# A change to a kernel

A Trainium2 kernel in raw Bass. Each change is traced through the code before it is run; then its result is given, and at the end why.

## The inputs

From the reference program:

~~~python
kernel_name = 'mk_metaformer_d1_conv_nhwc256_r2_0e5ce5'
~~~

The reference program's inputs, by name, type and shape:

~~~text
x: float32 [1, 192, 192, 128]
L0_conv_l_pair: float32 [1, 192, 192, 128]
L0_conv_protein_pair: float32 [1, 192, 192, 128]
L0_conv_inter_pair: float32 [1, 192, 192, 128]
L0_conv_z_mask: float32 [1, 192, 192]
L0_conv_ln_g: float32 [128]
L0_conv_ln_b: float32 [128]
L0_conv_lnc_g: float32 [64]
L0_conv_lnc_b: float32 [64]
L0_conv_Wg1: float32 [128, 64]
L0_conv_bg1: float32 [64]
L0_conv_Wg2: float32 [128, 64]
L0_conv_bg2: float32 [64]
L0_conv_Wg3: float32 [128, 64]
L0_conv_bg3: float32 [64]
L0_conv_W1: float32 [128, 64]
L0_conv_b1: float32 [64]
L0_conv_W2: float32 [128, 64]
L0_conv_b2: float32 [64]
L0_conv_W3: float32 [128, 64]
L0_conv_b3: float32 [64]
L0_conv_Wend: float32 [128, 128]
L0_conv_bend: float32 [128]
L0_conv_Wsum: float32 [64, 128]
L0_conv_bsum: float32 [128]
L0_ffn_Wr: float32 [128, 8]
L0_ffn_br: float32 [8]
L0_ffn_W1: float32 [8, 128, 256]
L0_ffn_b1: float32 [8, 256]
L0_ffn_W2: float32 [8, 256, 128]
L0_ffn_b2: float32 [8, 128]
L0_ffn_gamma: float32 [128]
L0_ffn_beta: float32 [128]
~~~

## The kernel

This version passes the check below. Parts that the changes do not touch are left out, as marked.

~~~python
from contextlib import ExitStack
import concourse.bass as bass
from concourse import mybir
F32 = mybir.dt.float32
F32R = mybir.dt.float32r
I32 = mybir.dt.int32
ALU = mybir.AluOpType
ACT = mybir.ActivationFunctionType
AX = mybir.AxisListType
P = 128
N = 192
CH = 128
HID = 64
BLOCK_A = 16
HALF_A = BLOCK_A // 2
NBLK = N // BLOCK_A
# ... lines 17 to 24 left out
FF = 256
NCHUNK = 2 * FF // P
# ... lines 27 to 31 left out
def need(eng, sem, value):
    if isinstance(value, int) and value <= 0:
        return
    eng.wait_ge(sem, value)
# ... lines 36 to 57 left out
def ln_step(nc, dve, step, stepped, before, stats, work, channels, mulv, addv, rstd, shift, plus=0.0):
# ... lines 59 to 67 left out
    elif step == 2:
        ins = v.scalar_tensor_tensor(sq, diff, 0.25 * mulv, diff, ALU.mult, ALU.mult)
    elif step == 3:
        ins = v.scalar_tensor_tensor(var, m2, mulv / channels, sq, ALU.mult, ALU.add)
# ... lines 72 to 75 left out
    elif step == 6:
        ins = v.tensor_scalar(y.bitcast(I32), t.bitcast(I32), -1.0, float(RSQRT_MAGIC), ALU.mult, ALU.add)
    elif step < 16:
        if step % 3 == 1:
            ins = v.tensor_tensor(t, y, y, ALU.mult)
        elif step % 3 == 2:
            ins = v.scalar_tensor_tensor(t, t, -0.5, var, ALU.mult, ALU.mult)
        else:
            ins = v.scalar_tensor_tensor(y, t, 1.5, y, ALU.add, ALU.mult)
    else:
        ins = v.scalar_tensor_tensor(shift, mean2, -0.5, y, ALU.mult, ALU.mult)
    ins.then_inc(stepped, 1)
def setup_parts(nc, d, s, ctx, ps):
    sb = lambda name, shape, dt=F32: ctx.enter_context(nc.sbuf_tensor(name, shape, dt))
    sem = lambda name: ctx.enter_context(nc.semaphore(name))
# ... lines 91 to 103 left out
    gate_order = ((0, "W1", "b1"), (64, "W2", "b2"), (128, "W3", "b3"),
# ... lines 105 to 116 left out
    loads += [(s[k][:], row(d[k]).broadcast_to([P, CH])) for k in ("gamma", "beta")]
# ... lines 118 to 132 left out
    def vector(dve):
# ... lines 134 to 139 left out
        v.tensor_scalar(fold[:], zeros[:], ln_b[:, 0:1], 1.0 / CH, ALU.add, ALU.mult).then_inc(folds_made, 1)
        v.tensor_scalar(foldc[:], zeros[0:HID, :], lnc_b[0:HID, 0:1], 1.0 / HID, ALU.add, ALU.mult).then_inc(folds_made, 1)
        chain.link(v.tensor_scalar(bias_row[:, 0:512], bias_row[:, 0:512], 1.0 / CH, None, ALU.mult))
        v.tensor_scalar(bias_row[:, 512:640], bias_row[:, 512:640], 1.0 / HID, None, ALU.mult).then_inc(folds_made, 1)
        dve.wait_ge(folded, 1)
        v.scalar_tensor_tensor(s["w_all"][:], w_raw[:], ln_g[:, 0:1], ps[:, 0, :], ALU.mult, ALU.add)
        dve.wait_ge(folded, 2)
        for h in range(2):
            half = slice(HID * h, HID * h + HID)
            v.scalar_tensor_tensor(s["ws2"][half, CH * h:CH * h + CH], ws_raw[half, :], lnc_g[half, 0:1],
                                   ps[half, 1, 0:CH], ALU.mult, ALU.add)
# ... lines 151 to 205 left out
def project_phase(nc, d, s):
    with ExitStack() as ctx:
        sb = lambda name, shape, dt=F32: ctx.enter_context(nc.sbuf_tensor(name, shape, dt))
        sem = lambda name: ctx.enter_context(nc.semaphore(name))
# ... lines 210 to 234 left out
        def ahead(G, step, last):
            if G + step < NG_A:
                return G + step, GROUPS_A[G + step]
            return None if last else (G + step, GROUPS_A[G + step - NG_A])
# ... lines 239 to 244 left out
        def loops(eng, body):
            body(0, False)
            with eng.Fori(1, NBLK - 1) as n:
                body(n, False)
            body(NBLK - 1, True)
        @block.sync
        def _(sp):
# ... lines 252 to 260 left out
            def body(n, last):
                for i in range(len(PASSES)):
                    if not last:
# ... lines 264 to 274 left out
                    else:
                        if last:
                            load_operands(N - BLOCK_A, N, NBLK)
# ... lines 278 to 281 left out
            with sp.Fori(1, NBLK - 1) as n:
                body(n, False)
            load_operands(0, N - BLOCK_A, NBLK - 1)
            body(NBLK - 1, True)
            for i in range(3):
                sp.wait_ge(stored[i], 48 * NBLK)
            sp.wait_ge(stored[3], 16 * NBLK)
        def norm(wait, engine_op, sem_out, n, G, which, last):
            if ahead(G, 3, last) is None:
                return
            count, (i, g, t0, size) = ahead(G, 3, last)
# ... lines 293 to 298 left out
        def _(act):
            def op(x, r, b):
                return nc.scalar.activation(x, x, ACT.Identity, bias=b, scale=r)
            def copy_turned(n, count, grp):
                i, g, t0, size = grp
                act.wait_ge(turned, NG_A * n + count + 1)
                need(act, projected, NG_A * n + count - 1)
                nc.scalar.copy(xT[:, count % 2, 0:size * P], psT[:, count % 2, 0:size * P]).then_inc(copied, 1)
            def body(n, last):
                for G, (i, g, t0, size) in enumerate(GROUPS_A):
                    norm(act.wait_ge, op, normed_act, n, G, act_tiles, last)
                    nxt = ahead(G, 1, last)
                    if nxt:
                        copy_turned(n, *nxt)
# ... lines 313 to 318 left out
                    need(act, multiplied, NG_A * n + G - 1)
# ... lines 320 to 324 left out
            copy_turned(0, 0, GROUPS_A[0])
            loops(act, body)
        @block.gpsimd
        def _(pool):
            def op(x, r, b):
                return nc.gpsimd.tensor_scalar(x, x, r, b, ALU.mult, ALU.add)
            def wait(sem, value):
                wait_by_event(pool, sem, value, pool_passed)
            def times_ab3(n, g):
                if g == 0:
                    need(pool, stored[3], 16 * n)
                pool.wait_ge(multiplied, NG_A * n + AT_IP + g + 1)
                tiles = slice(4 * g, 4 * g + 4)
                nc.gpsimd.tensor_tensor(q_out[:, tiles, :], ip_prod[:, g % 4, :].rearrange("p (t c) -> p t c", t=4),
                                        ab3[:, tiles, :], ALU.mult).then_inc(q_made, 1)
            def body(n, last):
                for G, (i, g, t0, size) in enumerate(GROUPS_A):
                    norm(wait, op, normed_pool, n, G, pool_tiles, last)
                    if i == 0:
# ... lines 344 to 346 left out
                        nc.gpsimd.tensor_tensor(gates, gates, zm, ALU.mult).then_inc(masked, 1)
                    if i == 3 and g >= 2:
                        times_ab3(n, g - 2)
                    if i == 0 and g < 2 and not (isinstance(n, int) and n == 0):
# ... lines 351 to 355 left out
            loops(pool, body)
            for g in (QG - 2, QG - 1):
                times_ab3(NBLK - 1, g)
        @block.tensor
        def _(pe):
# ... lines 361 to 364 left out
            def turn(n, count, grp):
# ... lines 366 to 368 left out
                need(pe, copied, NG_A * n + count - 1)
# ... lines 370 to 372 left out
            def body(n, last):
                for G, (i, g, t0, size) in enumerate(GROUPS_A):
                    nxt = ahead(G, 1, last)
                    if nxt:
                        turn(n, *nxt)
                    pe.wait_ge(copied, NG_A * n + G + 1)
                    need(pe, multiplied, NG_A * n + G - 2)
# ... lines 380 to 385 left out
            loops(pe, body)
        @block.vector
        def _(dve):
# ... lines 389 to 398 left out
            def coef_step(n, i, step):
                before = steps * (NP * n + i)
                mulv, addv = (1.0 + EPS5, EPS5 * EPS6) if i == 0 else (1.0, EPS5)
                if step == 0:
                    dve.wait_ge(statted, NP * n + i + 1)
                    if i == 0:
                        need(dve, turned, NG_A * (n - 1) + PASS_END[0])
# ... lines 406 to 414 left out
            def body(n, last):
                for G, (i, g, t0, size) in enumerate(GROUPS_A):
                    coefs, tiles = COEFS_A[G], STATS_A[G]
                    for k in range(max(len(coefs), len(tiles))):
                        if k < len(coefs) and not (last and coefs[k][1]):
                            coef_step(n + coefs[k][1], coefs[k][0], coefs[k][2])
                        if k < len(tiles) and not (last and tiles[k][1]):
# ... lines 422 to 426 left out
                    if g == 0 and i < 3:
                        need(dve, stored[i], 48 * n)
                    if i == 0 and g % 2 == 0:
                        need(dve, q_made, QG * (n - 1) + g // 2 + 1)
                    if i == 3:
                        need(dve, q_made, QG * n + g - 3)
# ... lines 433 to 436 left out
                    if i == 0:
                        z = psZ[:, G % 3, :, :]
                        gate = gate.rearrange("p (t c) -> p t c", t=size)
                        v.tensor_tensor(out, z[:, :, 0:2 * HID].rearrange("p t (g c) -> p t g c", c=CC),
                                        gate[:, :, 0:2 * HID].rearrange("p t (g c) -> p t g c", c=CC), ALU.mult)
                        v.tensor_tensor(ab3[:, t0:t0 + size, :], z[:, :, 2 * HID:3 * HID], gate[:, :, 2 * HID:3 * HID],
                                        ALU.mult).then_inc(multiplied, 1)
                    else:
                        z = psZ[:, G % 3, 0, :].rearrange("p (t c) -> p t c", t=size)[:, :, 0:HID]
                        gate = gate[:, 0:size * HID].rearrange("p (t c) -> p t c", t=size)
                        if i < 3:
                            v.tensor_tensor(out, z.rearrange("p t (g c) -> p t g c", c=CC),
                                            gate.rearrange("p t (g c) -> p t g c", c=CC), ALU.mult).then_inc(multiplied, 1)
                        else:
                            prod = ip_prod[:, g % 4, :].rearrange("p (t c) -> p t c", t=size)
                            v.tensor_tensor(prod, z, gate, ALU.mult).then_inc(multiplied, 1)
# ... lines 453 to 457 left out
            loops(dve, body)
# ... lines 459 to 468 left out
def triangle_phase(nc, d, s):
    with ExitStack() as ctx:
        sb = lambda name, shape, dt=F32: ctx.enter_context(nc.sbuf_tensor(name, shape, dt))
        sem = lambda name: ctx.enter_context(nc.semaphore(name))
# ... lines 473 to 480 left out
        def loops(eng, body):
            body(0, False)
            with eng.Fori(1, NCG // 2 - 1) as m:
                body(m, False)
            body(NCG // 2 - 1, True)
        @block.sync
        def _(sp):
            def body(m, last):
                for par in range(2):
                    g = 2 * m + par
                    need(sp, summed, CC * (g - 2) + CC if not isinstance(m, int) or m > 0 else 0)
                    if isinstance(m, int) and g == 0:
# ... lines 493 to 495 left out
            loops(sp, body)
# ... lines 497 to 503 left out
        def _(pe):
            ident = s["ident"]
            def turn(m, par, c):
# ... lines 507 to 509 left out
                need(pe, copied, 2 * CC * m + C - 1)
# ... lines 511 to 515 left out
            def body(m, last):
                for C in range(2 * CC):
# ... lines 518 to 520 left out
                    elif not last:
                        turn(m + 1, 0, 0)
                    pe.wait_ge(copied, 2 * CC * m + C + 1)
                    need(pe, taken, 2 * CC * m + C - 3)
# ... lines 525 to 536 left out
            loops(pe, body)
        @block.scalar
        def _(act):
            def body(m, last):
                for C in range(2 * CC):
                    par, c = divmod(C, CC)
                    act.wait_ge(turned, 2 * CC * m + C + 1)
                    need(act, summed, 2 * CC * m + C - 1)
                    nc.scalar.copy(ab1T[:, C % 2, :], psT[:, C % 2, 0:N])
                    nc.scalar.copy(sta_high[par][0:64, :, c], psT[0:64, C % 2, N:2 * N]).then_inc(copied, 1)
            loops(act, body)
        @block.vector
        def _(dve):
            tri = s["tri"][:].rearrange("p (n u) c -> p n u c", u=TPB)
            def body(m, last):
# ... lines 552 to 559 left out
            loops(dve, body)
# ... lines 561 to 563 left out
def mix_phase(nc, d, s):
    with ExitStack() as ctx:
        sb = lambda name, shape, dt=F32: ctx.enter_context(nc.sbuf_tensor(name, shape, dt))
        sem = lambda name: ctx.enter_context(nc.semaphore(name))
# ... lines 568 to 592 left out
        def loops(eng, slot, tail=0):
            for par in range(2):
                for j in range(PAIRS):
                    slot(0, par, j)
            with eng.Fori(1, NBLK // 2 - PEELED) as m:
                for par in range(2):
                    for j in range(PAIRS):
                        slot(m, par, j)
            for m in range(NBLK // 2 - PEELED, NBLK // 2):
                for par in range(2):
                    for j in range(PAIRS):
                        slot(m, par, j)
            for j in range(tail):
                slot(NBLK // 2, j // PAIRS, j % PAIRS)
        def there(m, par):
            return not isinstance(m, int) or 0 <= 2 * m + par < NBLK
# ... lines 609 to 616 left out
        def to_add(m, par, j):
            if isinstance(m, int) and (m, par) == (0, 0):
# ... lines 619 to 622 left out
        def _(sp):
# ... lines 624 to 626 left out
            def slot(m, par, j):
# ... lines 628 to 640 left out
            loops(sp, slot)
            for par in range(2):
                for k in range(len(CHUNKS)):
                    sp.wait_ge(stored[par][k], 16 * NBLK // 2)
        def norm_x(wait, op, sem_out, m, par, j, which):
# ... lines 646 to 651 left out
            if not isinstance(m, int) or PAIRS * n + j > 3:
# ... lines 653 to 655 left out
        def norm_tri(eng, op, sem_out, m, par, j, which):
# ... lines 657 to 659 left out
            need(eng, turned, PAIRS * n + j - 3)
# ... lines 661 to 663 left out
        def _(act):
            def op(out, x, r, b):
                return nc.scalar.activation(out, x, ACT.Identity, bias=b, scale=r)
            def copy_turned(m, par, j):
                c = PAIRS * (2 * m + par) + j
                act.wait_ge(turned, c + 1)
                need(act, tri_projected, c - 1)
                nc.scalar.copy(xT[:, j % 2, :], psT[:, j % 2, 0:3 * P]).then_inc(copied, 1)
            def slot(m, par, j):
                c = PAIRS * (2 * m + par) + j
                three, one = after(m, par, j, 3), after(m, par, j, 1)
                if three:
                    norm_x(act.wait_ge, op, normed_act, *three, 0)
                    norm_tri(act, op, tri_normed_act, *three, 0)
                if one:
                    copy_turned(*one)
                act.wait_ge(projected, c + 1)
                need(act, y_made, c - 1)
# ... lines 682 to 686 left out
            copy_turned(0, 0, 0)
            loops(act, slot)
        @block.gpsimd
        def _(pool):
            def op(out, x, r, b):
                return nc.gpsimd.tensor_scalar(out, x, r, b, ALU.mult, ALU.add)
# ... lines 693 to 700 left out
            def slot(m, par, j):
                n = 2 * m + par
                three = after(m, par, j, 3)
                if three:
                    norm_x(wait, op, normed_pool, *three, 1)
# ... lines 706 to 709 left out
                if 2 * j == CHUNKS[k][0]:
                    need(pool, stored[par][k], 16 * m)
                if not isinstance(m, int) or m > 0:
# ... lines 713 to 719 left out
            loops(pool, slot)
        @block.tensor
        def _(pe):
            w_end = s["w_all"][:, 6 * HID:6 * HID + CH]
            def turn(m, par, j):
# ... lines 725 to 727 left out
                need(pe, copied, c - 1)
# ... lines 729 to 734 left out
            def slot(m, par, j):
                n = 2 * m + par
                c = PAIRS * n + j
                if there(m, par):
                    one = after(m, par, j, 1)
                    if one:
                        turn(*one)
                    pe.wait_ge(copied, c + 1)
                    need(pe, gated, c - 1)
# ... lines 744 to 747 left out
                    need(pe, y_made, c - 1)
# ... lines 749 to 763 left out
            loops(pe, slot, PAIRS + ROUTE_FROM)
        @block.vector
        def _(dve):
# ... lines 767 to 771 left out
            def op(out, x, r, b):
                return v.tensor_scalar(out, x, r, b, ALU.mult, ALU.add)
# ... lines 774 to 780 left out
            def coef_step_t(m, par, step):
# ... lines 782 to 791 left out
                else:
                    dve.wait_ge(stepped_t, before + LN_STEPS + 1)
                    zm = s["mask"][:, bass.ds(TPB * n, TPB)].unsqueeze(1).broadcast_to([P, 2, TPB])
                    v.tensor_tensor(now, now, zm, ALU.mult).then_inc(coefst_ready, 1)
# ... lines 796 to 802 left out
            def coef_step_x2(m, par, step):
                n = 2 * m + par
                before = LN_STEPS * n
                if step == 0:
                    dve.wait_ge(statted_x, n + 1)
                    need(dve, routed, PAIRS * (n - 1) + 1)
# ... lines 809 to 813 left out
            def slot(m, par, j):
                n = 2 * m + par
                now, ahead, behind = there(m, par), there(*next_block(m, par)), there(*last_block(m, par))
                three = after(m, par, j, 3)
                first_t, per_t = (6, 7) if isinstance(m, int) and (m, par) == (0, 0) else (0, 4)
                first_x, per_x = 5, 4
                for part in range(max(per_t, per_x)):
# ... lines 821 to 824 left out
                    if part == 0 and three:
                        norm_tri(dve, op, tri_normed, *three, 1)
                    if part == 1 and now:
# ... lines 828 to 832 left out
                        need(dve, x2_made, c - 1)
                        v.tensor_tensor(y[:, j % 2], psW[:, j % 2, 0:2 * CH].rearrange("p (t c) -> p t c", t=2),
                                        gate[:, j % 2], ALU.mult).then_inc(y_made, 1)
# ... lines 836 to 850 left out
            loops(dve, slot, ROUTE_FROM)
# ... lines 852 to 855 left out
def route_phase(nc, d, s):
    with ExitStack() as ctx:
        sb = lambda name, shape, dt=F32: ctx.enter_context(nc.sbuf_tensor(name, shape, dt))
        sem = lambda name: ctx.enter_context(nc.semaphore(name))
# ... lines 860 to 871 left out
        w2_raw, b2_raw = sb("w2_raw", [P, NCHUNK, CH]), sb("b2_raw", [1, 2, CH])
        b2_row, b1_rows = sb("b2_row", [1, CH]), sb("b1_rows", [NCHUNK, P])
# ... lines 874 to 906 left out
        def _(pe):
# ... lines 908 to 920 left out
            nc.tensor.transpose(ps[:, 0, 0:NCHUNK], b1_rows[:], s["ident"][0:NCHUNK, 0:NCHUNK]).then_inc(b1_turned, 1)
# ... lines 922 to 924 left out
        def _(act):
            act.wait_ge(max_made, 1)
            nc.scalar.activation(vec[:, 0], ps[0:1, 1, 0:E], ACT.Exp, bias=scal[:, 0:1], accum_out=scal[:, 1:2]).then_inc(own_a, 1)
            act.wait_ge(probs_ready, 1)
            nc.scalar.activation(vec[:, 3], vec[:, 2], ACT.Exp, bias=scal[:, 3:4], accum_out=scal[:, 4:5]).then_inc(own_a, 1)
# ... lines 930 to 932 left out
        def _(dve):
# ... lines 934 to 938 left out
            v.tensor_scalar(mean[:], s["psR"][0:1, 0:CH], 1.0 / TOKENS, None, ALU.mult).then_inc(mean_made, 1)
# ... lines 940 to 943 left out
            v.tensor_scalar(scal[:, 0:1], scal[:, 2:3], -1.0, None, ALU.mult).then_inc(max_made, 1)
            dve.wait_ge(own_a, 1)
            L(v.reciprocal(scal[:, 7:8], scal[:, 1:2]))
            L(v.tensor_scalar(vec[:, 1], vec[:, 0], scal[:, 7:8], None, ALU.mult))
            L(v.tensor_scalar(vec[:, 2], vec[:, 1], CAPACITY / TOKENS, None, ALU.min))
            L(v.reduce_max(scal[:, 2:3], vec[:, 2], AX.X))
            v.tensor_scalar(scal[:, 3:4], scal[:, 2:3], -1.0, None, ALU.mult).then_inc(probs_ready, 1)
# ... lines 951 to 955 left out
            L(v.tensor_tensor(sq[:, 1], sq[:, 1], below, ALU.mult))
# ... lines 957 to 962 left out
            L(v.tensor_tensor(pick_v[:], pick[:], vec[:, 5].unsqueeze(1).broadcast_to([1, 2, E]), ALU.mult))
# ... lines 964 to 967 left out
            L(v.tensor_scalar(vec[:, 6], vec[:, 3], scal[:, 8:9], None, ALU.mult))
            L(v.tensor_tensor(pick_v[:], pick[:], vec[:, 6].unsqueeze(1).broadcast_to([1, 2, E]), ALU.mult))
# ... lines 970 to 974 left out
            v.tensor_tensor(w_pair[:, 1:2], scal[:, 6:7], w_pair[:, 0:1], ALU.mult).then_inc(weights_made, 1)
# ... lines 976 to 978 left out
            L(v.tensor_scalar(b2_raw[:, 1, :], b2_raw[:, 1, :], w_col[0:1, 1:2], None, ALU.mult))
            v.scalar_tensor_tensor(b2_row[:], b2_raw[:, 0, :], w_col[0:1, 0:1], b2_raw[:, 1, :], ALU.mult, ALU.add).then_inc(b2_made, 1)
            for k in range(2):
                half = slice(k * FF // P, (k + 1) * FF // P)
                v.tensor_scalar(s["w2"][:, half, :], w2_raw[:, half, :], w_col[:, k:k + 1], None, ALU.mult)
# ... lines 984 to 988 left out
            v.tensor_copy(s["b1"][:], ps[:, 0, 0:NCHUNK])
GROUPS_D = TPB // 4
def ffn_phase(nc, d, s):
    with ExitStack() as ctx:
        sb = lambda name, shape, dt=F32: ctx.enter_context(nc.sbuf_tensor(name, shape, dt))
        sem = lambda name: ctx.enter_context(nc.semaphore(name))
        G4 = 4 * CH
        x2 = s["x2"]
        x2b, vv, o_buf = sb("x2_beta", [P, TPB, CH]), sb("ffn_sum", [P, TPB, CH]), sb("out_buf", [P, TPB, CH])
        xh, xb, u = sb("xh_d", [P, 2, 4, CH]), sb("xh_b2", [P, 2, 4, CH]), sb("u_d", [P, 2, 4, CH])
        xT_high, xT_low = sb("xT_high", [P, 2, G4], F32R), sb("xT_low", [P, 2, G4], F32R)
        hT = sb("hT", [P, 2, NCHUNK, G4])
        stats, work, coef = sb("stats_d", [P, 2, 4, 6]), sb("work_d", [P, 6, 4]), sb("coef_d", [P, 2, 2, 4])
        psT = ctx.enter_context(nc.psum_tensor("psT_d", [P, 2, 512], F32))
        psH = ctx.enter_context(nc.psum_tensor("psH_d", [P, NCHUNK, 512], F32))
        psY = ctx.enter_context(nc.psum_tensor("psY_d", [P, 2, 512], F32))
        loaded, stored = s["x2_loaded"], [sem(f"stored_out_{i}") for i in range(len(CHUNKS))]
        normed, turned, copied, raised, gelued, lowered = (sem(f"{k}_d") for k in ("normed", "turned", "copied", "raised", "gelued", "lowered"))
        xb_made, x2b_made, v_made, u_made, scaled, final = (
            sem(k) for k in ("xb_made", "x2b_made", "v_made", "u_made", "scaled", "final"))
        split = sem("split_d")
        statted, stepped = sem("statted_d"), sem("coef_stepped_d")
        block = ctx.enter_context(nc.Block())
        NG = GROUPS_D
        def loops(eng, slot, tail=0):
            for n in range(2):
                for g in range(NG):
                    slot(n, g, False)
            with eng.Fori(2, NBLK - 1) as n:
                for g in range(NG):
                    slot(n, g, False)
            for g in range(NG):
                slot(NBLK - 1, g, True)
            for g in range(tail):
                slot(NBLK, g, True)
        def back(n, g, k):
            if g >= k:
                return (n, g - k) if not isinstance(n, int) or n < NBLK else None
            return None if isinstance(n, int) and n == 0 else (n - 1, g - k + NG)
        def following(n, g, last, k=1):
            if g + k < NG:
                return (n, g + k) if not isinstance(n, int) or n < NBLK else None
            return None if last else (n + 1, g + k - NG)
        @block.sync
        def _(sp):
            def store(m, k):
                lo, hi = CHUNKS[k]
                sp.wait_ge(final, NG * m + hi // 4)
                if hi <= LOW:
                    sp.dma_start(d["out"][bass.ds(BLOCK_A * m + lo, hi - lo), 0:P, :].rearrange("a b c -> b a c"),
                                 o_buf[:, lo:hi, :]).then_inc(stored[k], 16)
                else:
                    for h in range(2):
                        sp.dma_start(d["out"][bass.ds(BLOCK_A * m + HALF_A * h, HALF_A), P:N, :].rearrange("a b c -> b a c"),
                                     o_buf[64 * h:64 * h + 64, lo:hi, :]).then_inc(stored[k], 16)
            def slot(n, g, last):
                if g % 2 == 0:
                    return
                if g == NG - 1:
                    store(n, 0)
                elif not isinstance(n, int) or n > 0:
                    store(n - 1, g // 2 + 1)
                if not last:
                    sp.wait_ge(normed, NG * n + g + 1)
                    sp.wait_ge(x2b_made, NG * n + g + 1)
                    load_x2(sp, d, s, n + 1, g // 2)
            loops(sp, slot)
            store(NBLK - 1, 1)
            store(NBLK - 1, 2)
            for k in range(len(CHUNKS)):
                sp.wait_ge(stored[k], 16 * CHUNK_DMAS[k] * NBLK)
        @block.scalar
        def _(act):
            def copy_turned(n, g):
                act.wait_ge(turned, NG * n + g + 1)
                need(act, raised, NCHUNK * (NG * n + g - 1))
                nc.scalar.copy(xT_high[:, g % 2, :], psT[:, g % 2, :]).then_inc(copied, 1)
            def scale_v(n, g):
                act.wait_ge(stepped, LN_STEPS * (NG * n + g + 1))
                need(act, final, NG * n + g - 1)
                for i in range(4):
                    ins = nc.scalar.activation(u[:, g % 2, i, :], vv[:, 4 * g + i, :], ACT.Identity,
# ... lines 1071 to 1089 stand in the diff
        def _(pe):
            def turn(n, g):
                pe.wait_ge(normed, NG * n + g + 1)
                need(pe, split, NG * n + g - 1)
                for i in range(4):
                    ins = nc.tensor.transpose(psT[:, g % 2, i * P:i * P + P], xh[:, g % 2, i, :], s["ident"][:])
                ins.then_inc(turned, 1)
            def slot(n, g, last):
                pe.wait_ge(copied, NG * n + g + 1)
                pe.wait_ge(split, NG * n + g + 1)
                for f in range(NCHUNK):
                    need(pe, gelued, NCHUNK * (NG * n + g - 1) + f + 1)
                    high, low = (s[w][:, f * P:f * P + P] for w in ("w1_high", "w1_low"))
                    nc.tensor.matmul(psH[:, f, :], high, xT_high[:, g % 2, :], start=True, stop=False)
                    nc.tensor.matmul(psH[:, f, :], high, xT_low[:, g % 2, :], start=False, stop=False)
                    nc.tensor.matmul(psH[:, f, :], low, xT_high[:, g % 2, :], start=False, stop=True).then_inc(raised, 1)
                nxt = following(n, g, last)
                if nxt:
                    turn(*nxt)
                need(pe, v_made, NG * n + g - 1)
                for i in range(4):
                    for f in range(NCHUNK):
                        if i == 0:
                            pe.wait_ge(gelued, NCHUNK * (NG * n + g) + f + 1)
                        ins = nc.tensor.matmul(psY[:, g % 2, i * CH:i * CH + CH], hT[:, g % 2, f, i * P:i * P + P],
                                               s["w2"][:, f, :], start=(f == 0), stop=(f == NCHUNK - 1))
                ins.then_inc(lowered, 1)
            turn(0, 0)
            loops(pe, slot)
        @block.gpsimd
        def _(pool):
# ... lines 1121 to 1126 stand in the diff
                    need(pool, v_made, NG * n + g - 1)
                    nc.gpsimd.tensor_tensor(xb[:, g % 2], xh[:, g % 2], spread(s["b2"][:]), ALU.add).then_inc(xb_made, 1)
                    if 4 * g == CHUNKS[k][0]:
                        pool.wait_ge(loaded[k], 16 * (n + 1))
# ... lines 1131 to 1142 stand in the diff
            def norm(n, g, i):
                t = 4 * g + i
                if i == 0:
                    k = CHUNK_OF[t]
                    if t == CHUNKS[k][0]:
                        dve.wait_ge(loaded[k], 16 * (n + 1))
                    need(dve, turned, NG * n + g - 1)
                    need(dve, xb_made, NG * n + g - 1)
                r, b = (s["coef_2"][:, q, bass.ds(TPB * n + t, 1)] for q in range(2))
                ins = v.tensor_scalar(xh[:, g % 2, i, :], x2[:, t, :], r, b, ALU.mult, ALU.add)
                if i == 3:
                    ins.then_inc(normed, 1)
            def split_low(n, g):
                dve.wait_ge(copied, NG * n + g + 1)
                need(dve, raised, NCHUNK * (NG * n + g - 1))
                v.tensor_tensor(xT_low[:, g % 2, :], psT[:, g % 2, :], xT_high[:, g % 2, :].bitcast(F32), ALU.subtract
                                ).then_inc(split, 1)
            def stats_of(n, g, i):
                if i == 0:
                    dve.wait_ge(v_made, NG * n + g + 1)
                ins = v.bn_stats(stats[:, g % 2, i, :], vv[:, 4 * g + i, :])
                if i == 3:
                    ins.then_inc(statted, 1)
            def coef_step(n, g, step):
                before = LN_STEPS * (NG * n + g)
                if step == 0:
                    dve.wait_ge(statted, NG * n + g + 1)
                    need(dve, stepped, before)
                ln_step(nc, dve, step, stepped, before, stats[:, g % 2], work, CH, 1.0, EPS5, coef[:, g % 2, 0, :], coef[:, g % 2, 1, :])
            def finish(n, g):
                k = CHUNK_OF[4 * g]
                dve.wait_ge(scaled, NG * n + g + 1)
                if 4 * g == CHUNKS[k][0]:
                    need(dve, stored[k], 16 * CHUNK_DMAS[k] * n)
# ... lines 1177 to 1183 stand in the diff
                        coef_step(*two, step)
                    if step < 4 and nxt2:
# ... lines 1186 to 1195 stand in the diff
                    v.tensor_tensor(vv[:, 4 * g:4 * g + 4, :], psY[:, g % 2, :].rearrange("p (t c) -> p t c", t=4), xb[:, g % 2],
                                    ALU.add).then_inc(v_made, 1)
            for g in range(2):
# ... lines 1199 to 1205 stand in the diff
    d = dict(x=grid(x), lp=grid(l_pair), pp=grid(protein_pair), ip=grid(inter_pair), zm=z_mask.rearrange("o a b -> (o a) b"),
             ln_g=ln_g, ln_b=ln_b, lnc_g=lnc_g, lnc_b=lnc_b, Wg1=Wg1, bg1=bg1, Wg2=Wg2, bg2=bg2, Wg3=Wg3, bg3=bg3,
             W1=W1, b1=b1, W2=W2, b2=b2, W3=W3, b3=b3, Wend=Wend, bend=bend, Wsum=Wsum, bsum=bsum,
             Wr=Wr, br=br, W1e=W1e, b1e=b1e, W2e=W2e, b2e=b2e, gamma=gamma, beta=beta, out=grid(out))
    scratch = lambda name, shape: nc.dram_tensor(name, shape, F32, kind="Internal").ap()
    d["s_ab"] = scratch("scratch_ab", (N, 2 * NCG, N * CC))
    d["s_pp"] = scratch("scratch_pp", (N, NCG, N * CC))
    d["s_lp"] = scratch("scratch_lp", (N, NCG, N * CC))
    d["s_q"] = scratch("scratch_q", (NBLK, P, TPB * HID))
    d["s_x2"] = scratch("scratch_x2", (NBLK, P, TPB * CH))
    with ExitStack() as ctx:
        s = {}
        for name, shape in (("ident", [P, P]), ("ones", [P, P]), ("w_all", [P, 6 * HID + CH]), ("ws2", [P, 2 * CH]),
                            ("mask", [P, NBLK * TPB]), ("coef_x", [P, 2, NBLK * TPB]), ("coef_2", [P, 2, NBLK * TPB]),
                            ("w1", [P, 2 * FF]), ("w2", [P, NCHUNK, CH]), ("b1", [P, NCHUNK]), ("b2", [P, CH]),
                            ("gamma", [P, CH]), ("beta", [P, CH])):
            s[name] = ctx.enter_context(nc.sbuf_tensor(name, shape, F32))
        for name in ("w1_high", "w1_low"):
            s[name] = ctx.enter_context(nc.sbuf_tensor(name, [P, 2 * FF], F32R))
        s["x2"] = ctx.enter_context(nc.sbuf_tensor("x2_d", [P, TPB, CH], F32))
        s["x2_loaded"] = [ctx.enter_context(nc.semaphore(f"loaded_d_{k}")) for k in range(len(CHUNKS))]
        chunk_sems = lambda name: [ctx.enter_context(nc.semaphore(f"{name}_{k}")) for k in range(len(CHUNKS))]
        s["loaded_q"], s["loaded_x"] = chunk_sems("loaded_qc"), [chunk_sems(f"loaded_xc{par}") for par in range(2)]
        s["operands_loaded"] = [ctx.enter_context(nc.semaphore(f"loaded_{k}")) for k in ("even", "odd")]
        s["shared"] = ctx.enter_context(nc.sbuf_tensor("shared", [P, len(OPERANDS), N, CC], F32))
        s["operands"] = {name: s["shared"][:, k] for k, name in enumerate(OPERANDS)}
        project_phase(nc, d, s)
        with nc.sbuf_tensor("tri", [P, NBLK * TPB, HID], F32) as tri:
            s["tri"] = tri
            triangle_phase(nc, d, s)
            with nc.psum_tensor("psR", [P, 512], F32) as psR:
                s["psR"] = psR
                mix_phase(nc, d, s)
                route_phase(nc, d, s)
        ffn_phase(nc, d, s)
_CONV = ['l_pair', 'protein_pair', 'inter_pair', 'z_mask', 'ln_g', 'ln_b', 'lnc_g', 'lnc_b', 'Wg1', 'bg1', 'Wg2', 'bg2',
         'Wg3', 'bg3', 'W1', 'b1', 'W2', 'b2', 'W3', 'b3', 'Wend', 'bend', 'Wsum', 'bsum']
_FFN = ['Wr', 'br', 'W1', 'b1', 'W2', 'b2', 'gamma', 'beta']
_INS = ['x'] + ['L0_conv_' + n for n in _CONV] + ['L0_ffn_' + n for n in _FFN]
def kernel(**inputs):
    import numpy as _np
    import concourse.bacc as _bacc
    from concourse import mybir as _mybir
    from concourse.bass_utils import run_bass_kernel_spmd as _run
    nc = _bacc.Bacc("TRN2", target_bir_lowering=False, num_devices=1)
    arrays, args = {}, []
    for name in _INS:
        a = _np.ascontiguousarray(inputs[name])
        arrays[f"in_{name}_dram"] = a
        args.append(nc.dram_tensor(f"in_{name}_dram", a.shape, _mybir.dt.from_np(a.dtype), kind="ExternalInput").ap())
    out = nc.dram_tensor("out_0_dram", (1, N, N, CH), F32, kind="ExternalOutput").ap()
    metaformer_kernel(nc, *args, out)
    r = _run(nc, [arrays], core_ids=[0])
    return r.results[0]["out_0_dram"]
~~~

## The check

Each version is built for the chip and then run in the instruction-level simulator with its race detector on. The run must end, and the outputs must be finite and agree with the reference within bounds. A version can fail by a data race, a semaphore race, a deadlock, NaN or inf, wrong values, a read of memory that it has not written, or a refusal by the build. The simulator fills memory that was never written with NaN and refuses most reads of bytes that still belong to an earlier tile. The race detector takes semaphore waits and drains, with what follows from them, as order. Queue order serves between TensorE's matmuls and transposes, except in the row-tile case below; on another engine it does not order a compute instruction's write after an earlier compute instruction's read, whatever the distance. It also counts as data races, when nothing orders them, two engines on one PSUM bank and 32-partition quadrant, reads included; two matmuls from different row tiles of one tiling mode into one bank and quadrant; and two Pool instructions in which different Q7 cores both read or both write the same 16 partitions, the cores being counted from each operand's start partition. A wait on an engine's compute instruction covers its earlier compute instructions. Most reads of SBUF or PSUM bytes last written under another tensor's name are refused, padding included.

## Change 1, to the kernel above

~~~diff
--- before.py
+++ after.py
@@ -1071,19 +1071,17 @@
                                                bias=coef[:, g % 2, 1, i:i + 1], scale=coef[:, g % 2, 0, i:i + 1])
                 ins.then_inc(u_made, 1)
             def slot(n, g, last):
-                three = back(n, g, 3)
+                if not (isinstance(n, int) and n == NBLK):
+                    for f in range(NCHUNK):
+                        act.wait_ge(raised, NCHUNK * (NG * n + g) + f + 1)
+                        if f == 0:
+                            need(act, lowered, NG * n + g - 1)
+                        nc.scalar.activation(hT[:, g % 2, f, :], psH[:, f, :], ACT.Gelu, bias=s["b1"][:, f:f + 1]).then_inc(gelued, 1)
+                nxt, three = following(n, g, last), back(n, g, 3)
+                if nxt:
+                    copy_turned(*nxt)
                 if three:
                     scale_v(*three)
-                if isinstance(n, int) and n == NBLK:
-                    return
-                for f in range(NCHUNK):
-                    act.wait_ge(raised, NCHUNK * (NG * n + g) + f + 1)
-                    if f == 0:
-                        need(act, lowered, NG * n + g - 1)
-                    nc.scalar.activation(hT[:, g % 2, f, :], psH[:, f, :], ACT.Gelu, bias=s["b1"][:, f:f + 1]).then_inc(gelued, 1)
-                nxt = following(n, g, last)
-                if nxt:
-                    copy_turned(*nxt)
             copy_turned(0, 0)
             loops(act, slot, 3)
         @block.tensor
@@ -1121,6 +1119,11 @@
             def spread(row):
                 return row.unsqueeze(1).broadcast_to([P, 4, CH])
             def slot(n, g, last):
+                four = back(n, g, 4)
+                if four:
+                    m, h = four
+                    pool.wait_ge(u_made, NG * m + h + 1)
+                    nc.gpsimd.tensor_tensor(u[:, h % 2], u[:, h % 2], spread(s["gamma"][:]), ALU.mult).then_inc(scaled, 1)
                 if not (isinstance(n, int) and n == NBLK):
                     k = CHUNK_OF[4 * g]
                     pool.wait_ge(normed, NG * n + g + 1)
@@ -1131,12 +1134,7 @@
                     need(pool, final, NG * (n - 1) + g + 1)
                     nc.gpsimd.tensor_tensor(x2b[:, 4 * g:4 * g + 4, :], x2[:, 4 * g:4 * g + 4, :], spread(s["beta"][:]),
                                             ALU.add).then_inc(x2b_made, 1)
-                three = back(n, g, 3)
-                if three:
-                    m, h = three
-                    pool.wait_ge(u_made, NG * m + h + 1)
-                    nc.gpsimd.tensor_tensor(u[:, h % 2], u[:, h % 2], spread(s["gamma"][:]), ALU.mult).then_inc(scaled, 1)
-            loops(pool, slot, 3)
+            loops(pool, slot, 4)
         @block.vector
         def _(dve):
             v = nc.vector
@@ -1177,7 +1175,7 @@
                 tiles = slice(4 * g, 4 * g + 4)
                 v.tensor_tensor(o_buf[:, tiles, :], u[:, g % 2], x2b[:, tiles, :], ALU.add).then_inc(final, 1)
             def slot(n, g, last):
-                one, two, three = (back(n, g, k) for k in (1, 2, 3))
+                one, two, four = (back(n, g, k) for k in (1, 2, 4))
                 nxt, nxt2 = following(n, g, last), following(n, g, last, 2)
                 for step in range(LN_STEPS):
                     if two:
@@ -1186,10 +1184,10 @@
                         norm(*nxt2, step)
                     if 4 <= step < 8 and one:
                         stats_of(*one, step - 4)
-                    if step == 9 and nxt:
+                    if step == 8 and four:
+                        finish(*four)
+                    if step == 11 and nxt:
                         split_low(*nxt)
-                    if step == 13 and three:
-                        finish(*three)
                 if not (isinstance(n, int) and n == NBLK):
                     dve.wait_ge(lowered, NG * n + g + 1)
                     dve.wait_ge(xb_made, NG * n + g + 1)
@@ -1199,7 +1197,7 @@
                 for i in range(4):
                     norm(0, g, i)
             split_low(0, 0)
-            loops(dve, slot, 3)
+            loops(dve, slot, 4)
 def metaformer_kernel(nc, x, l_pair, protein_pair, inter_pair, z_mask, ln_g, ln_b, lnc_g, lnc_b, Wg1, bg1, Wg2, bg2,
                       Wg3, bg3, W1, b1, W2, b2, W3, b3, Wend, bend, Wsum, bsum, Wr, br, W1e, b1e, W2e, b2e, gamma, beta, out):
     grid = lambda ap: ap.rearrange("o a b c -> (o a) b c")
~~~

### Trace

1. Hunks, in the diff's order.
- ACT `slot`: the Gelu loop (`psH`, `hT`, `raised`, `lowered`, `gelued`) and `copy_turned` (`psT`, `xT_high`) now precede `scale_v(*three)` (`vv`, `coef`, `u`, `u_made`).
- Pool `slot`: the multiply of `u` by gamma goes from group back 3 at the slot's end to back 4 at its start (`u_made`, `scaled`); the tail goes from 3 to 4.
- DVE `slot`: `finish` goes from back 3 at step 13 to back 4 at step 8 (`scaled`, `u`, `x2b`, `o_buf`, `final`); `split_low` goes from step 9 to step 11 (`psT`, `xT_low`, `split`).
- DVE tail: 3 to 4.

Below, s is the global group or slot number, NG*n+g. `BLOCK_A = 16` rows of 192 over 128 partitions give 24 tiles, so NG = 6 is taken.

2. Trip counts. With n = 0, `back(0, g, 4)` is None for g < 4 and gives (0,0) at g = 4. In block 1, g = 0 gives (0,2). In the last block, g = 5 gives (11,1), and tail slots 0 to 3 give (11,2) to (11,5). Every group is therefore finished and scaled once. ACT keeps back 3 and tail 3, which gives (11,3) to (11,5) in the tail. In the tail, `following` returns None, so no copy is issued, and the Gelu guard skips n == NBLK. The counts close.

3. Can the new order deadlock? Pool slot s begins with `u_made` for s-4, which ACT makes at the end of its slot s-1.
- That `scale_v(s-4)` needs `stepped` through s-4, which DVE produces in slot s-2, and `need(act, final, NG * n + g - 1)`, that is finals through s-6, also DVE slot s-2.
- Before it, ACT slot s-1 needs `raised` for s-1 and `turned` for s. PE turns s after `normed` of s (DVE slot s-2) and `split` of s-1 (DVE slot s-2, step 11).
- DVE slot s then needs xb of s at step 0 through `norm`, and `scaled` of s-4 at step 8. Both are in Pool slot s.
- `split_low(s+1)` at step 11 needs ACT's copy of s+1. ACT makes it in slot s after Gelu of s, which needs `lowered` only through s-2.

All edges point backwards, and no cycle forms.

4. Stores. `store(n, 0)` at sync slot g = 5 needs finals of groups 0 and 1, assuming chunks of eight tiles, which the `g // 2` indexing suggests; the `CHUNKS` line is left out. DVE finishes group 1 at g = 5. `store(n-1, 1)` at g = 1 needs group 3 of n-1, finished in slot (n,1). `store(n-1, 2)` at g = 3 needs group 5, finished in slot (n,3). The following loads of x2 serve `norm` calls at least three slots later. No hang.

5. Is `x2b` overwritten before the later `finish` reads it? Pool slot s writes the bytes of s-6 after `need(pool, final, NG * (n - 1) + g + 1)`, that is final of s-6. DVE gives it in slot s-2. Closed, for progress as well.

6. `u`, two slots. `scale_v(s-3)` in ACT slot s overwrites group s-5. It waits for finals through s-5, and `finish(s-5)` reads `u` after Pool's `scaled`. Closed. `vv` of s overwrites s-6, which ACT read before `scaled` of s-6; DVE waited for that in `finish(s-6)`, slot s-2. Closed.

7. `psT` and `xT_high`. PE's turn of s+1 needs `split` through s-1, and `split_low` itself follows `copied`, so both readers of that bank are done. ACT's next copy into the same `xT_high` half needs `raised` through s-1, and `turned` of s+1 carries the split. The later step 11 does not alter this.

8. `coef`, two slots by `g % 2`. DVE slot s runs `coef_step` for s-2 and overwrites the coefficients of s-4. Step 6 writes `y.bitcast(I32)`. Is `y` the `rstd` operand? The naming lines of `ln_step` are left out, but the final Newton result at step 15 goes to `y`, step 16 writes only `shift`, and no step from 7 on writes any other destination that could be rstd. Steps 7 to 15 write only `t` and `y`, so the finished reciprocal root ends only in `y`, and `y` must be `coef[:, g % 2, 0, :]`.

9. The reader is ACT's `scale=coef[:, g % 2, 0, i:i + 1]` in `scale_v(s-4)`, at the end of ACT slot s-1. `finish(s-4)` waits for `scaled`, but at step 8, after the write at step 6. Is there an earlier wait? In a middle slot, `norm(*nxt2, 0)` at step 0 is for group s+2 and has `need(dve, xb_made, NG * n + g - 1)`, value s+1, so it needs xb of s. Pool slot s makes that xb after its own `pool.wait_ge(u_made, NG * m + h + 1)` for s-4. So for middle trips the write is ordered: s = 20 waits for xb 20, which follows `u_made` 17, the read of group 16.

10. Does that cover hold at the end? `following(n, g, last, 2)` is None in the last block for g = 4 and 5. Take slot (11,4), s = 70, with `two` = (11,2), group 68, half 0. It overwrites coefficients of (11,0), group 66, read in ACT slot 69. With no `norm` here, DVE's last knowledge of the others is:
- `lowered` of 69, through `gelued` of 69: ACT's Gelu in slot 69, now placed before `scale_v(66)`;
- `copied` of 70, from `split_low` in DVE slot 69: `copy_turned` also stands before `scale_v(66)`;
- `dve.wait_ge(xb_made, NG * n + g + 1)` at the end of slot 69: xb of 69, so Pool slot 69 and `u_made` of group 65 only;
- `finish(65)` in slot 69: `scaled` of 65.

None covers `scale_v(66)`. Steps 0 to 5 and `stats_of` of slot 70 wait only on DVE's own counters.

11. The step 6 write of `coef[:, 0, 0, :]` in slot 70 is thus unordered with ACT's four reads for group 66. Slot 71 repeats it with half 1 (69 over 67, read in ACT slot 70), and tail slots 0 and 1 do too. Previously, `finish(three)` in slot 69 waited for `scaled` of 66 before slot 70 began, and `scale_v` preceded the Gelu.

12. Forecast: the build has no new operand forms to refuse and no cycle is found. The first fault is a data race on `coef` between DVE and ACT in the last block, where no `norm` remains to carry Pool's wait. It is unordered on every schedule, whichever access lands first. Wrong values are only a possible result of the same fault.

Verdict before the run: it fails with a data race (chance of passing: 8 in 100).

### Result

The version failed with a data race.

~~~text
RaceCondition: Single-core race (core 0)
WRITE(coef_d) without proper synchronization with prior op READ(coef_d) which is Activation instruction #2464, but this WRITE is only synchronized with Activation instructions through #2463.
Prior Instruction I-13189 : ACT Activation wait:S[final]>=65 out=[dt.float32@u_d_set:[[1024, 128], [1, 128]]] in=[dt.float32@ffn_sum_set:[[3072, 128], [1, 128]], dt.float32@coef_d_set+4:[[16, 128], [1, 1]], dt.float32@coef_d_set:[[16, 128], [1, 1]], 0] func=ActivationFunctionType.Identity 
Current Instruction I-16345 : DVE TensorScalarPtr wait:S[coef_stepped_d]>=1162 out=[dt.int32@coef_d_set:[[16, 128], [1, 4]]] in=[dt.int32@work_d_set+20:[[24, 128], [1, 4]], -1, 1597463007] op0=AluOpType.mult reverse0=False op1=AluOpType.add reverse1=False apply_transpose=False is_tensor_scalar_addr=False is_scalar_tensor_tensor=False is_tensor_tensor_scan=False negate_second_output=False  update:S[coef_stepped_d]++1
~~~

## Trying a fix

Steps 10 and 11 hold. ACT's wait `final` >= 65 marks `scale_v` of group 66; DVE's `coef_stepped_d` >= 1162 is 17 * 68 + 6, group 68, step 6. `coef_step` itself must wait for `u_made` through group-2, in every block and the tail.

~~~diff
--- before.py
+++ after.py
@@ -1166,4 +1166,5 @@
                 if step == 0:
                     dve.wait_ge(statted, NG * n + g + 1)
+                    need(dve, u_made, NG * n + g - 1)
                     need(dve, stepped, before)
                 ln_step(nc, dve, step, stepped, before, stats[:, g % 2], work, CH, 1.0, EPS5, coef[:, g % 2, 0, :], coef[:, g % 2, 1, :])
~~~

For group 68 the new wait asks for 67 increments of `u_made`, so all four reads of group 66 precede steps 6 and 16. The risk is a deadlock: DVE slot s now waits for the end of ACT slot s-1. That slot needs `split`, `stepped` and `final` only from DVE slot s-2 or earlier, so no cycle closes. Groups 0 and 1 skip the wait. A hidden second race is the smaller remaining doubt. Chance of passing: 90 in 100.

The patched version passed the check.

The run confirms the cure: with the wait, neither this race nor a hidden fault shows; the patched version was not run on a chip. The cause's "must wait [...] in every block" is too wide: step 9 shows the middle slots covered by `xb_made`, so only slots 70 to 73 needed it. Placed at step 0, not step 6, it gives up the overlap of DVE's steps 0 to 5 there with ACT's reads. The change's reordering stays whole.

## Why change 1 failed

The deciding rule, that two engines are ordered only by a semaphore, is the Trainium skill's overview of the architecture: it calls unsynchronised access to the same memory a real hazard. Before the change, `finish(*three)` in slot 69 waited for `scaled` of group 66 before slot 70 began, and so protected `coef` as a side effect. A chip is exposed too: an early write would feed a wrong scale.

The trace in hindsight. Steps 9 to 11 decided it, and they hold.

Step 8 inferred `y` with the naming lines left out; the message settles it with its write to `coef_d_set` at offset 0. Step 1's NG = 6 rested on the left-out `TPB`; the counts in the message fit it. Step 4 rested on the left-out `CHUNKS`; the patched version ran to its end and passed, which agrees with it.

To carry over. When a consumer's wait is moved a slot later in a software pipeline, recheck every buffer whose reuse that wait also ordered, especially in the last block, where look-ahead steps and the waits inside them vanish.
